# A change to a kernel

A Trainium2 kernel in raw Bass. Each change is traced through the code before it is run; then its result is given, and at the end why.

## The inputs

The reference program's inputs, by name, type and shape:

~~~text
x: float32 [8, 128, 256]
ctx_2048: float32 [8, 128, 256]
L0_xattn_Wi: float32 [768, 16]
L0_xattn_bi: float32 [16]
L0_xattn_Wf: float32 [768, 16]
L0_xattn_bf: float32 [16]
L0_xattn_ln_scale: float32 [256]
L0_ffn_w_gate: float32 [1024, 256]
L0_ffn_w_up: float32 [1024, 256]
L0_ffn_w_down: float32 [256, 1024]
~~~

## The kernel

This version passes the check below. Parts that the changes do not touch are left out, as marked.

~~~python
from contextlib import ExitStack
import numpy as np
import concourse.bass as bass
from concourse import mybir
P = 128
B, S, E, NH = 8, 128, 256, 16
DH = E // NH
I = 1024
NJ = 4
HG = NH // NJ
EC = E // P
IC = I // P
VW = 32
EPS_LN, EPS_M, EPS_Q = 1e-5, 1e-6, 1e-5
QB = 128.0
MAGIC = 12582912.0
LOWEST = -3.0e38
HC = P // DH
FIRST = P + 6 * 2 * NH + 2 + HC
SECOND = 4 * P + E + HG * S
ALU = mybir.AluOpType
ACT = mybir.ActivationFunctionType
AX = mybir.AxisListType
F32 = mybir.dt.float32
BF16 = mybir.dt.bfloat16
def after(eng, sem, count):
    if isinstance(count, int) and count <= 0:
        return
    eng.wait_ge(sem, count)
def build(nc, x_h, ctx_h, ctxt_h, first_h, second_h, wg_h, wu_h, wd_h, out_h, scratch):
    with ExitStack() as ctx:
        def sb(name, shape, dt=F32):
            return ctx.enter_context(nc.sbuf_tensor(name, shape, dt))
        def sem(name):
            return ctx.enter_context(nc.semaphore(name))
        bank = [ctx.enter_context(nc.psum_tensor(f"bank{i}", [P, 512], F32)) for i in range(4)]
        pair = [ctx.enter_context(nc.psum_tensor(f"pair{i}", [P, 1024], F32)) for i in range(2)]
        bank += [pair[0][:, 0:512], pair[0][:, 512:1024], pair[1][:, 0:512], pair[1][:, 512:1024]]
        x = sb("x", [P, B, E])
        v = sb("v", [P, B * NH, DH])
        ctxt = sb("ctxt", [P, EC, B, S])
        first = sb("first", [P, FIRST])
        second = sb("second", [P, SECOND])
        ident = first[:, 0:P]
        wgate = first[:, P:P + 6 * 2 * NH].rearrange("p (c w) -> p c w", c=3 * EC)
        bias = first[:, FIRST - HC - 2:FIRST - HC]
        mask = first[:, FIRST - HC:FIRST]
        had = second[:, 0:4 * P]
        ln = second[:, 4 * P:4 * P + E]
        ind = second[0:12, 4 * P + E:SECOND]
        wkv = sb("wkv", [P, EC, 2 * NH])
        identb = sb("identb", [P, P], BF16)
        indb = sb("indb", [12, HG * S], BF16)
        ones = sb("ones", [P, P])
        mhalf = sb("mhalf", [P, NH])
        stats = sb("stats", [P, B, 6])
# ... lines 57 to 59 left out
        qt = sb("qt", [P, EC, B, S])
# ... lines 61 to 73 left out
        cmat = sb("cmat", [P, NJ, HG * S])
        hsq = sb("hsq", [P, 2, NH, DH])
        small = sb("small", [P, 2, 8, NH])
        hn = sb("hn", [P, 2, NH, DH + 1])
        hln = sb("hln", [P, 2, E])
        x1 = sb("x1", [P, B, E])
        xn = x1
        logit_rows = cmat[0:2 * NH, 0:2, :]
        fabs, fexp, fln, fmin = (cmat[:, 2, S * n:S * n + S] for n in range(4))
        logf, fcum, mrun, mrow = (cmat[:, 3, S * n:S * n + S] for n in range(4))
        hts = sb("hts", [P, HG * S])
        stats2 = sb("stats2", [P, 2, 6])
        mv2 = sb("mv2", [P, 2, 2])
        veps2 = sb("veps2", [P, 2])
# ... lines 88 to 92 left out
        wf = [sb(f"wf{n}", [P, 2048]) for n in range(3)]
        wneg = sb("wneg", [P, 2048], BF16)
        wq = [sb(f"wq{n}", [P, 2048], BF16) for n in range(3)]
        wsum = sb("wsum", [P, 3])
# ... lines 97 to 104 left out
        inter = qt[:, 0, :, :].rearrange("p b s -> p (b s)")
        bf1 = cmat[:, 0:2, :].rearrange("p a n -> p (a n)")
        bf2 = cmat[:, 2:4, :].rearrange("p a n -> p (a n)")
        it = dt_[:, 0:2, :].rearrange("p a n -> p (a n)")
# ... lines 109 to 111 left out
        first_in = sem("first_in")
        second_in = sem("second_in")
        ctxt_in = sem("ctxt_in")
        v_in = sem("v_in")
        pool_const = sem("pool_const")
# ... lines 117 to 119 left out
        wkv_ok = sem("wkv_ok")
# ... lines 121 to 126 left out
        qt_ok = sem("qt_ok")
        logitp_ok = sem("logitp_ok")
        logitr_ok = sem("logitr_ok")
# ... lines 130 to 135 left out
        gate_step = sem("gate_step")
        mrow_ok = sem("mrow_ok")
        mrowt_ok = sem("mrowt_ok")
        enm_ok = sem("enm_ok")
# ... lines 140 to 145 left out
        wabs_ok = sem("wabs_ok")
# ... lines 147 to 186 left out
        gate_ok = sem("gate_ok")
        up_ok = sem("up_ok")
        silu_ok = sem("silu_ok")
        inter_ok = sem("inter_ok")
        bf1_ok = sem("bf1_ok")
        bf2_ok = sem("bf2_ok")
        itp_ok = sem("itp_ok")
        it_ok = sem("it_ok")
        had_ok = sem("had_ok")
        hmax_ok = sem("hmax_ok")
        hclip_ok = sem("hclip_ok")
        hrec_ok = sem("hrec_ok")
        hk_ok = sem("hk_ok")
# ... lines 200 to 206 left out
        wf_in = [sem(f"wf_in{n}") for n in range(3)]
# ... lines 208 to 211 left out
        pvt = bank[6]
        nat = bank[7].rearrange("p (h w) -> p h w", w=VW)
        gate2, up2 = bank[0:2], bank[2:4]
        tr2, had2 = pair[0], pair[1]
        groups = [(b, j) for b in range(B) for j in range(NJ)]
        NG = len(groups)
        @block.sync
        def _(sp):
            for n in range(2):
                sp.dma_start(x[:, 4 * n:4 * n + 4, :], x_h[:, 4 * n:4 * n + 4, :]).then_inc(x_in[n], 16)
            sp.dma_start(second[:, :], second_h).then_inc(second_in, 16)
            sp.dma_start(v[:, :, :], ctx_h).then_inc(v_in, 16)
            for n, w_h in enumerate((wg_h, wu_h, wd_h)):
                sp.dma_start(wf[n][:, :], w_h).then_inc(wf_in[n], 16)
            sp.wait_ge(indb_ok, 1)
            for h in range(HG):
                sp.dma_start(grhs[0:12, h, :, :], indb[:, S * h:S * h + S].rearrange("r (o s) -> r o s", o=1)
                             .to_broadcast([12, B * NJ, S])).then_inc(ind_in, 16)
            sp.wait_ge(parts_ok, 3)
            sp.dma_start(scratch, parts[:, :, :, :]).then_inc(parts_out, 16)
            sp.wait_ge(parts_out, 16)
            sp.wait_ge(pool_const, 3)
            sp.dma_start(grhs[12:15, :, :, :].rearrange("n h g s -> n (h g) s"),
                         scratch[:, :, 1, :].rearrange("p n s -> n p s")).then_inc(rows_in, 16)
            sp.dma_start(glhs[0:4, :, :], scratch[:, 0, 0, :].rearrange("(h g) t -> h g t", h=HG)
                         ).then_inc(rows_in, 16)
            for b in range(B):
                sp.wait_ge(xq_ok, b + 1)
                sp.dma_start_transpose(xqt[:, b, :, :], xq[:, b, :]).then_inc(xqt_in[b], 16)
            for b in range(B):
                sp.wait_ge(outb_ok, b + 1)
                sp.dma_start(out_h[:, b, :], outb[:, b % 2, :]).then_inc(out_done[b % 2], 16)
            for u in range(2):
                sp.wait_ge(out_done[u], 16 * B // 2)
        @block.scalar
        def _(act):
            act.dma_start(first[:, :], first_h).then_inc(first_in, 16)
            act.dma_start(ctxt[:, :, :, :], ctxt_h).then_inc(ctxt_in, 16)
            for b in range(B):
                act.wait_ge(qtp_ok, b + 1)
                nc.scalar.copy(qt[:, :, b, :], bank[4 + b % 2][:, 0:E].rearrange("p (c s) -> p c s", c=EC)
                               ).then_inc(qt_ok, 1)
            def head_blocks(b):
                after(act, qk_ok, NJ * (b - 1))
                for h in range(HC):
                    nc.scalar.activation(qblk[:, b % 2, :, h, :], qt[:, :, b, :], ACT.Copy, scale=mask[:, h:h + 1]
                                         ).then_inc(q_ok, 1)
            for hf in range(2):
                act.wait_ge(logitp_ok, hf + 1)
                nc.scalar.copy(logit_rows[:, hf, :], bank[hf][0:2 * NH, :]).then_inc(logitr_ok, 1)
            act.wait_ge(first_in, 16)
            act.wait_ge(qt_ok, B)
            head_blocks(0)
            act.wait_ge(gatep_ok, 1)
            nc.scalar.activation(fabs[:, :], bank[3][:, 0:S], ACT.Abs, bias=bias[:, 1:2]).then_inc(fabs_ok, 1)
            act.wait_ge(fabs_ok, 1)
            nc.scalar.activation(fexp[:, :], fabs[:, :], ACT.Exp, scale=-1.0).then_inc(fexp_ok, 1)
            act.wait_ge(fexp_ok, 1)
            nc.scalar.activation(fln[:, :], fexp[:, :], ACT.Ln, bias=1.0).then_inc(fln_ok, 1)
            act.wait_ge(mrowt_ok, 1)
            nc.scalar.activation(enm[:, :, :, :].rearrange("p h b j -> p (h b j)"), bank[1][:, 0:P], ACT.Exp,
                                 scale=-1.0).then_inc(enm_ok, 1)
            head_blocks(1)
            act.wait_ge(parts_out, 16)
            act.wait_ge(pool_const, 3)
            for k in range(1, 3):
                act.dma_start(glhs[HG * k:HG * k + HG, :, :],
                              scratch[:, k, 0, :].rearrange("(h g) t -> h g t", h=HG)).then_inc(rows_in, 16)
            def abs_sum(n):
                act.wait_ge(wf_in[n], 16)
                after(act, wabs_ok, n)
                nc.scalar.activation(wneg[:, :], wf[n][:, :], ACT.Abs, accum_out=wsum[:, n:n + 1]
                                     ).then_inc(wabs_ok, 1)
            def evacuate(b):
                act.wait_ge(pv_ok, NJ * (b + 1))
                after(act, nat_ok, b)
                nc.scalar.copy(hts[:, :], pvt[:, :]).then_inc(hts_ok, 1)
            def square(b):
                act.wait_ge(nat_ok, b + 1)
                after(act, hvar_ok, b - 1)
                nc.scalar.activation(hsq[:, b % 2, :, :], nat[:, :, 0:DH], ACT.Square).then_inc(hsq_ok, 1)
                after(act, hln_ok, b - 1)
                nc.scalar.copy(hn[:, b % 2, :, :], nat[:, :, 0:DH + 1]).then_inc(hn_ok, 1)
            def exps(b):
                if b == 1:
                    act.wait_ge(vaug_ok, 1)
                for j in range(NJ):
                    n = NJ * b + j
                    act.wait_ge(expo_ok, n + 1)
                    after(act, c_ok, n - 2 * NJ + 1)
                    nc.scalar.activation(dtiles[n % (2 * NJ)], expo_bank[n % 2][:, :], ACT.Exp).then_inc(exp_ok, 1)
            abs_sum(0)
            exps(0)
            abs_sum(1)
            abs_sum(2)
            for b in range(B + 1):
                if b >= 1:
                    square(b - 1)
                if b + 1 < B:
                    exps(b + 1)
                if b + 2 < B:
                    head_blocks(b + 2)
                if b < B:
                    evacuate(b)
            def silu(b):
                act.wait_ge(gate_ok, b + 1)
                after(act, inter_ok, b - 1)
                for hf in range(2):
                    nc.scalar.activation(sg[:, b % 2, 512 * hf:512 * hf + 512], gate2[hf][:, :], ACT.Silu,
                                         scale=gsc[:, b:b + 1]).then_inc(silu_ok, 1)
            def channels(b, half):
                act.wait_ge(itp_ok, 2 * b + 1 + half)
                after(act, had_ok, b)
                nc.scalar.copy(it[:, 512 * half:512 * half + 512], tr2[:, 512 * half:512 * half + 512]
                               ).then_inc(it_ok, 1)
            for i in range(-2, B + 1):
                if 0 <= i - 1:
                    act.wait_ge(hqtp_ok, i)
                    after(act, down_ok, i - 1)
                    nc.scalar.copy(hqt[:, :], tr2.bitcast(BF16)[:, 0:I]).then_inc(hqt_ok, 1)
                if i + 2 < B:
                    silu(i + 2)
# ... lines 334 to 342 left out
        def _(pool):
            nc.gpsimd.memset(ones[:, :], 1.0).then_inc(pool_const, 1)
            nc.gpsimd.memset(mhalf[:, :], -0.5).then_inc(pool_const, 1)
            for n in range(2):
                sl = slice(4 * n, 4 * n + 4)
                pool.wait_ge(mv_ok, 4 * n + 4)
                nc.gpsimd.tensor_scalar(veps[:, sl], mv[:, sl, 1], EPS_LN, 1.0, ALU.add, ALU.mult
                                        ).then_inc(veps_ok, 1)
                pool.wait_ge(veps_ok, n + 1)
                pool.wait_ge(pool_const, 2)
                nc.gpsimd.tensor_tensor(rstd[:, sl], veps[:, sl], mhalf[:, 0:4], ALU.pow).then_inc(rstd_ok, 1)
            nc.gpsimd.memset(glhs[:, :, :], 1.0).then_inc(pool_const, 1)
            nc.gpsimd.memset(vaug[:, :, DH:VW], 0.0).then_inc(zero_ok, 1)
            pool.wait_ge(zero_ok, 1)
            nc.gpsimd.memset(vaug[:, :, DH:DH + 1], 1.0).then_inc(pool_const, 1)
            pool.wait_ge(vsum_ok, 2)
            nc.gpsimd.tensor_tensor(vaug[:, :, 0:DH], v[:, :, :],
                                    vsum[:, :].rearrange("p (h o) -> p h o", o=1).to_broadcast([P, B * NH, DH]),
                                    ALU.add).then_inc(vaug_ok, 1)
            def select(b, j):
                n = NJ * b + j
                pool.wait_ge(exp_ok, n + 1)
                d = dtiles[n % (2 * NJ)].rearrange("p (h s) -> p h s", h=HG)
                nc.gpsimd.affine_select(out=d, in_=d, compare_op=ALU.is_ge, fill=0.0, base=0,
                                        pattern=[[0, HG], [1, S]], channel_multiplier=-1).then_inc(mask_ok, 1)
            def head_factor(b, half):
                u = b % 2
                sl = slice(8 * half, 8 * half + 8)
                if half == 0:
                    pool.wait_ge(hvr_ok, b + 1)
                    after(pool, hout_ok, b - 1)
                    nc.gpsimd.tensor_scalar(small[:, u, 5, :], small[:, u, 4, :], 1.0 / DH, EPS_M, ALU.mult,
                                            ALU.add).then_inc(hve_ok, 1)
                    pool.wait_ge(hve_ok, b + 1)
                nc.gpsimd.tensor_tensor(small[:, u, 6, sl], small[:, u, 5, sl], mhalf[:, sl], ALU.pow
                                        ).then_inc(hrs_ok, 1)
                if half == 1:
                    pool.wait_ge(hrs_ok, 2 * b + 2)
                    nc.gpsimd.tensor_tensor(small[:, u, 7, :], small[:, u, 6, :], small[:, u, 1, :], ALU.mult
                                            ).then_inc(hfac_ok, 1)
            def rstd_ffn(b):
                u = b % 2
                pool.wait_ge(mv2_ok, b + 1)
                after(pool, yk_ok, 3 * (b - 1))
                nc.gpsimd.tensor_scalar(veps2[:, u:u + 1], mv2[:, u, 1:2], EPS_LN, 1.0, ALU.add, ALU.mult
                                        ).then_inc(veps2_ok, 1)
                pool.wait_ge(veps2_ok, b + 1)
                nc.gpsimd.tensor_tensor(rstd2[:, u:u + 1], veps2[:, u:u + 1], mhalf[:, 0:1], ALU.pow
                                        ).then_inc(rstd2_ok, 1)
            for b in range(-1, B + 2):
                if b + 1 < B:
                    for j in range(NJ):
                        select(b + 1, j)
                if 0 <= b - 1 < B:
                    head_factor(b - 1, 0)
                    head_factor(b - 1, 1)
                if 0 <= b - 2:
                    rstd_ffn(b - 2)
        @block.tensor
        def _(pe):
            pe.wait_ge(first_in, 16)
            for b in range(B):
                pe.wait_ge(xn_ok, b + 1)
                after(pe, qt_ok, b - 1)
                for c in range(EC):
                    last = nc.tensor.transpose(bank[4 + b % 2][:, P * c:P * c + P], xn[:, b, P * c:P * c + P],
                                               ident[:, :])
                last.then_inc(qtp_ok, 1)
            pe.wait_ge(wkv_ok, 1)
            pe.wait_ge(ctxt_in, 16)
            for hf in range(2):
                for c in range(EC):
                    nc.tensor.matmul(bank[hf][0:2 * NH, :], wkv[:, c, :], ctxt[:, c, 4 * hf:4 * hf + 4, :],
                                     start=(c == 0), stop=False)
                pe.wait_ge(qt_ok, 4 * hf + 4)
                for c in range(EC):
                    last = nc.tensor.matmul(bank[hf][0:2 * NH, :], wgate[:, c, :], qt[:, c, 4 * hf:4 * hf + 4, :],
                                            start=False, stop=(c == EC - 1))
                last.then_inc(logitp_ok, 1)
            for hf in range(2):
                pe.wait_ge(logitr_ok, hf + 1)
                for b in range(4):
                    last = nc.tensor.transpose(bank[2][:, 2 * NH * (4 * hf + b):2 * NH * (4 * hf + b) + 2 * NH],
                                               logit_rows[:, hf, S * b:S * b + S], ident[0:2 * NH, 0:2 * NH])
            last.then_inc(logitn_ok, 1)
            pe.wait_ge(logit_ok, 2)
            for n, to in enumerate((bank[0], bank[3])):
                last = nc.tensor.transpose(to[:, 0:S],
                                           logits[:, n, :, :, :].rearrange("p h b j -> p (h b j)"), ident[:, :])
            last.then_inc(gatep_ok, 1)
            pe.wait_ge(mrow_ok, 1)
            nc.tensor.transpose(bank[1][:, 0:P], mrow[:, :], ident[:, :]).then_inc(mrowt_ok, 1)
            def exponent(n):
                after(pe, exp_ok, n - 1)
                nc.tensor.matmul(expo_bank[n % 2][:, :], glhs[:, n, :], grhs[:, :, n, :], start=True, stop=True
                                 ).then_inc(expo_ok, 1)
            def scores(b):
                for j in range(NJ):
                    c, half = divmod(j, 2)
                    after(pe, c_ok, NJ * (b - 1) + j + 1)
                    pe.wait_ge(q_ok, HC * (b + 1))
                    nc.tensor.matmul(qk_bank[j][:, :], ctxt[:, c, b, :],
                                     qblk[:, b % 2, c, HG * half:HG * half + HG, :], start=True, stop=True
                                     ).then_inc(qk_ok, 1)
            def values(b, j):
                pe.wait_ge(c_ok, NJ * b + j + 1)
                after(pe, hts_ok, b)
                for h in range(HG):
                    last = nc.tensor.matmul(pvt[VW * h:VW * h + VW, S * j:S * j + S],
                                            vaug[:, NH * b + HG * j + h, :], cmat[:, j, S * h:S * h + S],
                                            start=True, stop=True)
                last.then_inc(pv_ok, 1)
            def natural(b):
                pe.wait_ge(hts_ok, b + 1)
                after(pe, hsq_ok, b)
                after(pe, hn_ok, b)
                if b == 0:
                    pe.wait_ge(wmean_ok, 1)
                for j in range(NJ):
                    last = nc.tensor.transpose(bank[7][:, P * j:P * j + P], hts[:, P * j:P * j + P], ident[:, :])
                last.then_inc(nat_ok, 1)
            pe.wait_ge(rows_in, 16 * 4)
            pe.wait_ge(ind_in, 16 * HG)
            pe.wait_ge(pool_const, 4)
            pe.wait_ge(enm_ok, 1)
            for n in range(NJ):
                exponent(n)
            for b in range(B):
                scores(b)
                if b == 0:
                    pe.wait_ge(wabs_ok, 3)
                    nc.tensor.matmul(bank[7][:, 0:3], ones[:, :], wsum[:, :], start=True, stop=True
                                     ).then_inc(wtot_ok, 1)
                if b >= 1:
                    natural(b - 1)
                if b + 1 < B:
                    for n in range(NJ * (b + 1), NJ * (b + 2)):
                        exponent(n)
                if b == 0:
                    pe.wait_ge(vaug_ok, 1)
                for j in range(NJ):
                    values(b, j)
            def transposed(b, half):
                if half == 0:
                    pe.wait_ge(bf2_ok, 2 * (b + 1))
                    after(pe, hqt_ok, b - 1)
                else:
                    after(pe, outb_ok, b - 1)
                for k in range(4 * half, 4 * half + 4):
                    last = nc.tensor.transpose(tr2[:, P * k:P * k + P], bf2[:, P * k:P * k + P], ident[:, :])
                last.then_inc(itp_ok, 1)
            def project(b, n):
                banks = gate2 if n == 0 else up2
                if n == 0:
                    pe.wait_ge(xqt_in[b], 16)
                    after(pe, silu_ok, 2 * b)
                else:
                    after(pe, inter_ok, b)
                for hf in range(2):
                    for c in range(EC):
                        last = nc.tensor.matmul(banks[hf][:, :], xqt[:, b, c, :],
                                                wq[n][:, I * c + 512 * hf:I * c + 512 * hf + 512],
                                                start=(c == 0), stop=(c == EC - 1))
                last.then_inc(gate_ok if n == 0 else up_ok, 1)
            def hadamard(b):
                after(pe, hq_ok, b)
                for k in range(0, IC, 2):
                    if k % (IC // 2) == 0:
                        pe.wait_ge(it_ok, 2 * b + 1 + 2 * k // IC)
                    for m in range(2):
                        last = nc.tensor.matmul(had2[:, P * k:P * k + 2 * P], it[:, P * (k + m):P * (k + m) + P],
                                                had[:, 2 * P * m:2 * P * m + 2 * P], start=(m == 0), stop=(m == 1))
                last.then_inc(had_ok, 1)
            def ints_transposed(b):
                pe.wait_ge(hqi_ok, b + 1)
                pe.wait_ge(it_ok, min(2 * b + 3, 2 * B))
                for k in range(IC):
                    last = nc.tensor.transpose(tr2.bitcast(BF16)[:, P * k:P * k + P], hqi[:, P * k:P * k + P],
                                               identb[:, :])
                last.then_inc(hqtp_ok, 1)
            def down(b):
                pe.wait_ge(hqt_ok, b + 1)
                pe.wait_ge(it_ok, 2 * min(b + 2, B))
                for k in range(IC):
                    last = nc.tensor.matmul(tr2[:, 512:512 + E], hqt[:, P * k:P * k + P],
                                            wq[2][:, E * k:E * k + E], start=(k == 0), stop=(k == IC - 1))
                last.then_inc(down_ok, 1)
            pe.wait_ge(identb_ok, 1)
            pe.wait_ge(c_ok, NG)
            pe.wait_ge(exp_ok, NG)
            pe.wait_ge(wq_ok, 3)
            for i in range(-2, B + 1):
# ... lines 535 to 540 left out
                if i + 2 < B:
                    project(i + 2, 0)
                if i == -2:
                    natural(B - 1)
                if 0 <= i - 1:
                    down(i - 1)
                if 0 <= i + 1 < B:
                    transposed(i + 1, 0)
                if i + 2 < B:
                    project(i + 2, 1)
                if 0 <= i + 1 < B:
                    transposed(i + 1, 1)
        @block.vector
        def _(dve):
            for n in range(2):
# ... lines 556 to 561 left out
                if n == 0:
                    dve.wait_ge(first_in, 16)
                    nc.vector.tensor_tensor(wkv[:, :, :], wgate[:, EC:2 * EC, :], wgate[:, 2 * EC:3 * EC, :],
                                            ALU.add).then_inc(wkv_ok, 1)
                    nc.vector.tensor_copy(identb[:, :], ident[:, :]).then_inc(identb_ok, 1)
                dve.wait_ge(rstd_ok, n + 1)
                for b in range(4 * n, 4 * n + 4):
                    nc.vector.tensor_scalar(xn[:, b, :], x[:, b, :], mv[:, b, 0:1], rstd[:, b:b + 1],
                                            ALU.subtract, ALU.mult).then_inc(xn_ok, 1)
            dve.wait_ge(second_in, 16)
            nc.vector.tensor_copy(indb[:, :], ind[:, :]).then_inc(indb_ok, 1)
            dve.wait_ge(v_in, 16)
            nc.vector.tensor_reduce(vsum[:, :], v[:, :, :], AX.X, ALU.add).then_inc(vsum_ok, 1)
            dve.wait_ge(vsum_ok, 1)
            nc.vector.tensor_scalar(vsum[:, :], vsum[:, :], -1.0 / DH, None, ALU.mult).then_inc(vsum_ok, 1)
            dve.wait_ge(logitn_ok, 1)
            for n in range(2):
                nc.vector.tensor_copy(logits[:, 1 - n, :, :, :].rearrange("p h b j -> p b j h"),
                                      bank[2].rearrange("p (b w) -> p b w", b=16)[:, 0:B, NH * (1 - n):NH * (2 - n)]
                                      .rearrange("p b (j h) -> p b j h", h=HG)).then_inc(logit_ok, 1)
            ig, fg = bank[0][:, 0:S], bank[3][:, 0:S]
            dve.wait_ge(gatep_ok, 1)
            dve.wait_ge(fabs_ok, 1)
            nc.vector.tensor_scalar(fmin[:, :], fg, bias[:, 1:2], 0.0, ALU.add, ALU.min
                                    ).then_inc(gate_step, 1)
            dve.wait_ge(gate_step, 1)
            dve.wait_ge(fln_ok, 1)
            nc.vector.tensor_tensor(logf[:, :], fmin[:, :], fln[:, :], ALU.subtract).then_inc(gate_step, 1)
            dve.wait_ge(gate_step, 2)
            dve.wait_ge(pool_const, 1)
            nc.vector.tensor_tensor_scan(fcum[:, :], ones[:, :], logf[:, :], 0.0, ALU.mult, ALU.add
                                         ).then_inc(gate_step, 1)
            dve.wait_ge(gate_step, 3)
            nc.vector.scalar_tensor_tensor(out=gm[:, 0, :], in0=ig, scalar=bias[:, 0:1], in1=fcum[:, :],
                                           op0=ALU.add, op1=ALU.subtract).then_inc(gate_step, 1)
# ... lines 597 to 619 left out
            def quantise_weight(n):
                after(dve, wq_ok, n)
                nc.vector.tensor_scalar(wneg[:, :], wf[n][:, :], wthr[:, 1, n:n + 1], None, ALU.is_lt
                                        ).then_inc(wneg_ok, 1)
                dve.wait_ge(wneg_ok, n + 1)
                nc.vector.scalar_tensor_tensor(out=wq[n][:, :], in0=wf[n][:, :], scalar=wthr[:, 0, n:n + 1],
                                               in1=wneg[:, :], op0=ALU.is_gt, op1=ALU.subtract
                                               ).then_inc(wq_ok, 1)
# ... lines 628 to 633 left out
            def head_stats(b):
                u = b % 2
                sm = small[:, u, :, :]
                if b == 0:
                    dve.wait_ge(enm_ok, 1)
                dve.wait_ge(hsq_ok, b + 1)
                dve.wait_ge(hn_ok, b + 1)
                after(dve, hfac_ok, b - 1)
                den = sm[:, 0, :].rearrange("p (j h) -> p j h", h=HG)
                total = hn[:, u, :, DH].rearrange("p (j h) -> p j h", h=HG)
                nc.vector.scalar_tensor_tensor(out=den, in0=total, scalar=-1.0,
                                               in1=enm[:, :, b, :].rearrange("p h j -> p j h"), op0=ALU.mult,
                                               op1=ALU.max).then_inc(den_ok, 1)
                nc.vector.tensor_reduce(sm[:, 2, :], hsq[:, u, :, :], AX.X, ALU.add).then_inc(hvar_ok, 1)
                dve.wait_ge(den_ok, 2 * b + 1)
                nc.vector.tensor_tensor(sm[:, 0, :], hn[:, u, :, DH], sm[:, 0, :], ALU.max).then_inc(den_ok, 1)
                dve.wait_ge(den_ok, 2 * b + 2)
                nc.vector.tensor_scalar(sm[:, 0, :], sm[:, 0, :], EPS_M, None, ALU.add).then_inc(dene_ok, 1)
                dve.wait_ge(dene_ok, b + 1)
                nc.vector.reciprocal(sm[:, 1, :], sm[:, 0, :]).then_inc(rden_ok, 1)
                dve.wait_ge(rden_ok, b + 1)
                nc.vector.tensor_tensor(sm[:, 3, :], sm[:, 1, :], sm[:, 1, :], ALU.mult).then_inc(rden2_ok, 1)
                dve.wait_ge(rden2_ok, b + 1)
                dve.wait_ge(hvar_ok, b + 1)
                nc.vector.tensor_tensor(sm[:, 4, :], sm[:, 3, :], sm[:, 2, :], ALU.mult).then_inc(hvr_ok, 1)
            def head_out(b):
                u = b % 2
                dve.wait_ge(hfac_ok, b + 1)
                f = small[:, u, 7, :].rearrange("p (h o) -> p h o", o=1).to_broadcast([P, NH, DH])
                nc.vector.tensor_tensor(hn[:, u, :, 0:DH], hn[:, u, :, 0:DH], f, ALU.mult).then_inc(hout_ok, 1)
            def ffn_stats(b):
                u = b % 2
                dve.wait_ge(hout_ok, b + 1)
                nc.vector.tensor_tensor(hln[:, u, :].rearrange("p (h d) -> p h d", h=NH), hn[:, u, :, 0:DH],
                                        ln[:, :].rearrange("p (h d) -> p h d", h=NH), ALU.mult).then_inc(hln_ok, 1)
                dve.wait_ge(hln_ok, b + 1)
                nc.vector.tensor_tensor(x1[:, b, :], x[:, b, :], hln[:, u, :], ALU.add).then_inc(x1_ok, 1)
                dve.wait_ge(x1_ok, b + 1)
                nc.vector.bn_stats(stats2[:, u, :], x1[:, b, :]).then_inc(stats2_ok, 1)
                dve.wait_ge(stats2_ok, b + 1)
                nc.vector.bn_aggr(mv2[:, u, :], stats2[:, u, :]).then_inc(mv2_ok, 1)
                dve.wait_ge(mv2_ok, b + 1)
                nc.vector.tensor_scalar(y[:, u, :], x1[:, b, :], mv2[:, u, 0:1], None, ALU.subtract
                                        ).then_inc(y_ok, 1)
                dve.wait_ge(y_ok, b + 1)
                nc.vector.tensor_reduce(tiny[:, u, 0:1], y[:, u, :], AX.X, ALU.max, apply_absolute_value=True
                                        ).then_inc(ymax_ok, 1)
            def quantise_tokens(b):
                u = b % 2
                ti = tiny[:, u, :]
                dve.wait_ge(rstd2_ok, b + 1)
                dve.wait_ge(ymax_ok, b + 1)
                nc.vector.tensor_scalar(ti[:, 1:2], ti[:, 0:1], rstd2[:, u:u + 1], EPS_Q, ALU.mult, ALU.max
                                        ).then_inc(yclip_ok, 1)
                dve.wait_ge(yclip_ok, b + 1)
                nc.vector.reciprocal(ti[:, 2:3], ti[:, 1:2]).then_inc(yrec_ok, 1)
                nc.vector.tensor_scalar(gsc[:, b:b + 1], ti[:, 1:2], wmean[:, 0:1], 1.0 / QB, ALU.mult, ALU.mult
                                        ).then_inc(yk_ok, 1)
                nc.vector.tensor_scalar(usc[:, b:b + 1], ti[:, 1:2], wmean[:, 1:2], 1.0 / (QB * 32.0), ALU.mult,
                                        ALU.mult).then_inc(yk_ok, 1)
                dve.wait_ge(yrec_ok, b + 1)
                nc.vector.tensor_scalar(ti[:, 3:4], ti[:, 2:3], rstd2[:, u:u + 1], QB, ALU.mult, ALU.mult
                                        ).then_inc(yk_ok, 1)
                dve.wait_ge(yk_ok, 3 * (b + 1))
                nc.vector.tensor_scalar(yq[:, u, :], y[:, u, :], ti[:, 3:4], MAGIC, ALU.mult, ALU.add
                                        ).then_inc(yq_ok, 1)
                dve.wait_ge(yq_ok, b + 1)
                nc.vector.tensor_scalar(xq[:, b, :], yq[:, u, :], MAGIC, QB - 1, ALU.subtract, ALU.min
                                        ).then_inc(xq_ok, 1)
            def product(b):
                dve.wait_ge(silu_ok, 2 * (b + 1))
                dve.wait_ge(up_ok, b + 1)
                after(dve, bf1_ok, 2 * b)
                for hf in range(2):
                    last = nc.vector.tensor_tensor(inter[:, 512 * hf:512 * hf + 512], up2[hf][:, :],
                                                   sg[:, b % 2, 512 * hf:512 * hf + 512], ALU.mult)
                last.then_inc(inter_ok, 1)
            def butterflies(b):
                dve.wait_ge(inter_ok, b + 1)
                after(dve, bf2_ok, 2 * b)
                nc.vector.tensor_tensor(bf1[:, 0:512], inter[:, 0:512], inter[:, 512:I], ALU.add
                                        ).then_inc(bf1_ok, 1)
                nc.vector.tensor_tensor(bf1[:, 512:I], inter[:, 0:512], inter[:, 512:I], ALU.subtract
                                        ).then_inc(bf1_ok, 1)
                dve.wait_ge(bf1_ok, 2 * (b + 1))
                after(dve, itp_ok, 2 * b)
                s4 = bf1[:, :].rearrange("p (a m n) -> p m a n", a=2, m=2)
                d4 = bf2[:, :].rearrange("p (a m n) -> p m a n", a=2, m=2)
                nc.vector.tensor_tensor(d4[:, 0, :, :], s4[:, 0, :, :], s4[:, 1, :, :], ALU.add
                                        ).then_inc(bf2_ok, 1)
                nc.vector.tensor_tensor(d4[:, 1, :, :], s4[:, 0, :, :], s4[:, 1, :, :], ALU.subtract
                                        ).then_inc(bf2_ok, 1)
            def hidden_scale(b):
                u = b % 2
                ft = ftiny[:, u, :]
                dve.wait_ge(had_ok, b + 1)
                nc.vector.tensor_reduce(ft[:, 0:1], had2[:, :], AX.X, ALU.max, apply_absolute_value=True
                                        ).then_inc(hmax_ok, 1)
                dve.wait_ge(hmax_ok, b + 1)
                nc.vector.tensor_scalar(ft[:, 1:2], ft[:, 0:1], usc[:, b:b + 1], EPS_Q, ALU.mult, ALU.max
                                        ).then_inc(hclip_ok, 1)
                dve.wait_ge(hclip_ok, b + 1)
                nc.vector.reciprocal(ft[:, 2:3], ft[:, 1:2]).then_inc(hrec_ok, 1)
                nc.vector.tensor_scalar(ft[:, 4:5], ft[:, 1:2], wmean[:, 2:3], 1.0 / QB, ALU.mult, ALU.mult
                                        ).then_inc(hrec_ok, 1)
                dve.wait_ge(hrec_ok, 2 * (b + 1))
                nc.vector.tensor_scalar(ft[:, 3:4], ft[:, 2:3], usc[:, b:b + 1], QB, ALU.mult, ALU.mult
                                        ).then_inc(hk_ok, 1)
            def hidden_ints(b):
                dve.wait_ge(hq_ok, b + 1)
                after(dve, hqtp_ok, b)
                nc.vector.tensor_scalar(hqi[:, :], hq[:, :], MAGIC, QB - 1, ALU.subtract, ALU.min
                                        ).then_inc(hqi_ok, 1)
            def result(b):
                u = b % 2
                dve.wait_ge(down_ok, b + 1)
                after(dve, out_done[u], 16 * (b // 2))
                nc.vector.scalar_tensor_tensor(out=outb[:, u, :], in0=tr2[:, 512:512 + E],
                                               scalar=ftiny[:, u, 4:5], in1=x1[:, b, :], op0=ALU.mult,
                                               op1=ALU.add).then_inc(outb_ok, 1)
            for b in range(B):
                if 0 <= b - 2:
# ... lines 756 to 762 left out
                if 0 <= b - 2:
                    ffn_stats(b - 2)
                if 0 <= b - 3:
                    quantise_tokens(b - 3)
                if b < 3:
                    quantise_weight(b)
            head_out(B - 2)
            head_stats(B - 1)
            product(0)
            butterflies(0)
            head_out(B - 1)
            for i in range(-1, B + 1):
                if 0 <= i < B:
                    hidden_scale(i)
                if 0 <= i - 1:
                    result(i - 1)
                if 0 <= i < B:
                    hidden_ints(i)
                if i + 2 < B:
                    product(i + 2)
                    butterflies(i + 2)
                if i == -1:
                    ffn_stats(B - 2)
                    quantise_tokens(B - 3)
                    ffn_stats(B - 1)
                elif i <= 1:
                    quantise_tokens(B - 2 + i)
def kernel(**inputs):
    import concourse.bacc as bacc
    from concourse.bass_utils import run_bass_kernel_spmd as run
    f = {k: np.asarray(a) for k, a in inputs.items()}
    ctx_n = f["ctx_2048"]
    wif = np.concatenate([f["L0_xattn_Wi"], f["L0_xattn_Wf"]], axis=1).reshape(3, E, 2 * NH)
# ... lines 796 to 800 left out
    h128 = (1 - 2 * bits).astype(np.float32)
    bias = np.stack([np.broadcast_to(f[k].reshape(NJ, HG).T[:, None, :], (HG, B, NJ)).reshape(P)
                     for k in ("L0_xattn_bi", "L0_xattn_bf")], axis=1)
    head_mask = (i128[:, None] // DH == np.arange(HC)).astype(np.float32) / np.float32(np.sqrt(DH))
    indicator = np.zeros((P, HG * S), np.float32)
    indicator[0:3 * HG] = np.repeat(np.tile(np.eye(HG, dtype=np.float32), (3, 1)), S, axis=1)
    arrays = {
        "x_in_dram": f["x"].transpose(1, 0, 2),
        "ctx_in_dram": ctx_n.transpose(1, 0, 2).reshape(S, B * NH, DH),
        "ctxt_in_dram": ctx_n.reshape(B, S, EC, P).transpose(3, 2, 0, 1),
        "first_in_dram": np.concatenate([
            np.eye(P, dtype=np.float32),
            wif.reshape(3 * EC, P, 2 * NH).transpose(1, 0, 2).reshape(P, 6 * 2 * NH),
            bias, head_mask], axis=1),
        "second_in_dram": np.concatenate([
            h128, h128, h128, -h128, np.broadcast_to(f["L0_xattn_ln_scale"], (P, E)), indicator], axis=1),
        "wg_in_dram": f["L0_ffn_w_gate"].T.reshape(EC, P, I).transpose(1, 0, 2).reshape(P, EC * I),
        "wu_in_dram": f["L0_ffn_w_up"].T.reshape(EC, P, I).transpose(1, 0, 2).reshape(P, EC * I),
        "wd_in_dram": f["L0_ffn_w_down"].T.reshape(IC, P, E).transpose(1, 0, 2).reshape(P, IC * E),
    }
    arrays = {k: np.ascontiguousarray(a) for k, a in arrays.items()}
    nc = bacc.Bacc("TRN2", target_bir_lowering=False, num_devices=1)
    args = [nc.dram_tensor(k, a.shape, mybir.dt.from_np(a.dtype), kind="ExternalInput").ap()
            for k, a in arrays.items()]
    out = nc.dram_tensor("out_dram", (S, B, E), F32, kind="ExternalOutput").ap()
    scratch = nc.dram_tensor("parts_scratch", (P, 3, 2, S), BF16, kind="Internal").ap()
# ... lines 827 to 830 left out
~~~

## The check

Each version is built for the chip and then run in the instruction-level simulator with its race detector on. The run must end, and the outputs must be finite and agree with the reference within bounds. A version can fail by a data race, a semaphore race, a deadlock, NaN or inf, wrong values, a read of memory that it has not written, or a refusal by the build. The simulator fills memory that was never written with NaN and refuses most reads of bytes that still belong to an earlier tile.

## Change 1, to the kernel above

~~~diff
--- before.py
+++ after.py
@@ -16,8 +16,8 @@
 MAGIC = 12582912.0
 LOWEST = -3.0e38
 HC = P // DH
-FIRST = P + 6 * 2 * NH + 2 + HC
-SECOND = 4 * P + E + HG * S
+FIRST = P + 6 * 2 * NH + 2 * NH + 2 + HC
+SECOND = P + E + HG * S
 ALU = mybir.AluOpType
 ACT = mybir.ActivationFunctionType
 AX = mybir.AxisListType
@@ -43,11 +43,12 @@
         second = sb("second", [P, SECOND])
         ident = first[:, 0:P]
         wgate = first[:, P:P + 6 * 2 * NH].rearrange("p (c w) -> p c w", c=3 * EC)
+        eyes = first[:, FIRST - HC - 2 - 2 * NH:FIRST - HC - 2]
         bias = first[:, FIRST - HC - 2:FIRST - HC]
         mask = first[:, FIRST - HC:FIRST]
-        had = second[:, 0:4 * P]
-        ln = second[:, 4 * P:4 * P + E]
-        ind = second[0:12, 4 * P + E:SECOND]
+        had = second[:, 0:P]
+        ln = second[:, P:P + E]
+        ind = second[0:12, P + E:SECOND]
         wkv = sb("wkv", [P, EC, 2 * NH])
         identb = sb("identb", [P, P], BF16)
         indb = sb("indb", [12, HG * S], BF16)
@@ -78,7 +79,7 @@
         hln = sb("hln", [P, 2, E])
         x1 = sb("x1", [P, B, E])
         xn = x1
-        logit_rows = cmat[0:2 * NH, 0:2, :]
+        logit_rows = cmat[:, 0, :]
         fabs, fexp, fln, fmin = (cmat[:, 2, S * n:S * n + S] for n in range(4))
         logf, fcum, mrun, mrow = (cmat[:, 3, S * n:S * n + S] for n in range(4))
         hts = sb("hts", [P, HG * S])
@@ -190,6 +191,9 @@
         inter_ok = sem("inter_ok")
         bf1_ok = sem("bf1_ok")
         bf2_ok = sem("bf2_ok")
+        bf3_ok = sem("bf3_ok")
+        bf2d_ok = sem("bf2d_ok")
+        bf3d_ok = sem("bf3d_ok")
         itp_ok = sem("itp_ok")
         it_ok = sem("it_ok")
         had_ok = sem("had_ok")
@@ -215,6 +219,11 @@
         tr2, had2 = pair[0], pair[1]
         groups = [(b, j) for b in range(B) for j in range(NJ)]
         NG = len(groups)
+        def stage(eng, to, src, half, gap, done):
+            s4, d4 = (t[:, 512 * half:512 * half + 512].rearrange("p (a m n) -> p m a n", m=2, n=P * gap)
+                      for t in (src, to))
+            for m, op in enumerate((ALU.add, ALU.subtract)):
+                eng.tensor_tensor(d4[:, m, :, :], s4[:, 0, :, :], s4[:, 1, :, :], op).then_inc(done, 1)
         @block.sync
         def _(sp):
             for n in range(2):
@@ -256,32 +265,31 @@
                 for h in range(HC):
                     nc.scalar.activation(qblk[:, b % 2, :, h, :], qt[:, :, b, :], ACT.Copy, scale=mask[:, h:h + 1]
                                          ).then_inc(q_ok, 1)
-            for hf in range(2):
-                act.wait_ge(logitp_ok, hf + 1)
-                nc.scalar.copy(logit_rows[:, hf, :], bank[hf][0:2 * NH, :]).then_inc(logitr_ok, 1)
-            act.wait_ge(first_in, 16)
-            act.wait_ge(qt_ok, B)
-            head_blocks(0)
+            def abs_sum(n):
+                act.wait_ge(wf_in[n], 16)
+                after(act, wabs_ok, n)
+                nc.scalar.activation(wneg[:, :], wf[n][:, :], ACT.Abs, accum_out=wsum[:, n:n + 1]
+                                     ).then_inc(wabs_ok, 1)
+            act.wait_ge(logitp_ok, 1)
+            nc.scalar.copy(logit_rows, bank[0][:, :]).then_inc(logitr_ok, 1)
             act.wait_ge(gatep_ok, 1)
             nc.scalar.activation(fabs[:, :], bank[3][:, 0:S], ACT.Abs, bias=bias[:, 1:2]).then_inc(fabs_ok, 1)
             act.wait_ge(fabs_ok, 1)
             nc.scalar.activation(fexp[:, :], fabs[:, :], ACT.Exp, scale=-1.0).then_inc(fexp_ok, 1)
             act.wait_ge(fexp_ok, 1)
             nc.scalar.activation(fln[:, :], fexp[:, :], ACT.Ln, bias=1.0).then_inc(fln_ok, 1)
+            act.wait_ge(first_in, 16)
+            act.wait_ge(qt_ok, B)
+            head_blocks(0)
             act.wait_ge(mrowt_ok, 1)
             nc.scalar.activation(enm[:, :, :, :].rearrange("p h b j -> p (h b j)"), bank[1][:, 0:P], ACT.Exp,
                                  scale=-1.0).then_inc(enm_ok, 1)
-            head_blocks(1)
+            abs_sum(0)
             act.wait_ge(parts_out, 16)
             act.wait_ge(pool_const, 3)
             for k in range(1, 3):
                 act.dma_start(glhs[HG * k:HG * k + HG, :, :],
                               scratch[:, k, 0, :].rearrange("(h g) t -> h g t", h=HG)).then_inc(rows_in, 16)
-            def abs_sum(n):
-                act.wait_ge(wf_in[n], 16)
-                after(act, wabs_ok, n)
-                nc.scalar.activation(wneg[:, :], wf[n][:, :], ACT.Abs, accum_out=wsum[:, n:n + 1]
-                                     ).then_inc(wabs_ok, 1)
             def evacuate(b):
                 act.wait_ge(pv_ok, NJ * (b + 1))
                 after(act, nat_ok, b)
@@ -300,10 +308,10 @@
                     act.wait_ge(expo_ok, n + 1)
                     after(act, c_ok, n - 2 * NJ + 1)
                     nc.scalar.activation(dtiles[n % (2 * NJ)], expo_bank[n % 2][:, :], ACT.Exp).then_inc(exp_ok, 1)
-            abs_sum(0)
-            exps(0)
             abs_sum(1)
             abs_sum(2)
+            exps(0)
+            head_blocks(1)
             for b in range(B + 1):
                 if b >= 1:
                     square(b - 1)
@@ -393,14 +401,32 @@
                 if b + 1 < B:
                     for j in range(NJ):
                         select(b + 1, j)
-                if 0 <= b - 1 < B:
+                if 0 <= b - 1 < B - 1:
                     head_factor(b - 1, 0)
                     head_factor(b - 1, 1)
-                if 0 <= b - 2:
+                if 0 <= b - 2 < B - 2:
                     rstd_ffn(b - 2)
+            for b in range(B):
+                pool.wait_ge(bf1_ok, 2 * b + 1)
+                stage(nc.gpsimd, bf2, bf1, 1, 2, bf2d_ok)
+                pool.wait_ge(bf2d_ok, 2 * (b + 1))
+                stage(nc.gpsimd, bf1, bf2, 1, 1, bf3d_ok)
+                if b == 1:
+                    head_factor(B - 1, 0)
+                    head_factor(B - 1, 1)
+                    rstd_ffn(B - 2)
+                if b == 2:
+                    rstd_ffn(B - 1)
         @block.tensor
         def _(pe):
             pe.wait_ge(first_in, 16)
+            def part_logits(w, src):
+                for hf in range(2):
+                    for c in range(EC):
+                        q = 2 * NH * (EC * hf + c)
+                        last = nc.tensor.matmul(bank[0][q:q + 2 * NH, :], w[:, c, :], src[:, c, 4 * hf:4 * hf + 4, :],
+                                                start=(w is wkv), stop=(w is wgate))
+                return last
             for b in range(B):
                 pe.wait_ge(xn_ok, b + 1)
                 after(pe, qt_ok, b - 1)
@@ -408,22 +434,18 @@
                     last = nc.tensor.transpose(bank[4 + b % 2][:, P * c:P * c + P], xn[:, b, P * c:P * c + P],
                                                ident[:, :])
                 last.then_inc(qtp_ok, 1)
-            pe.wait_ge(wkv_ok, 1)
-            pe.wait_ge(ctxt_in, 16)
+                if b == 3:
+                    pe.wait_ge(wkv_ok, 1)
+                    pe.wait_ge(ctxt_in, 16)
+                    part_logits(wkv, ctxt)
+            pe.wait_ge(qt_ok, B)
+            part_logits(wgate, qt).then_inc(logitp_ok, 1)
+            pe.wait_ge(logitr_ok, 1)
             for hf in range(2):
-                for c in range(EC):
-                    nc.tensor.matmul(bank[hf][0:2 * NH, :], wkv[:, c, :], ctxt[:, c, 4 * hf:4 * hf + 4, :],
-                                     start=(c == 0), stop=False)
-                pe.wait_ge(qt_ok, 4 * hf + 4)
-                for c in range(EC):
-                    last = nc.tensor.matmul(bank[hf][0:2 * NH, :], wgate[:, c, :], qt[:, c, 4 * hf:4 * hf + 4, :],
-                                            start=False, stop=(c == EC - 1))
-                last.then_inc(logitp_ok, 1)
-            for hf in range(2):
-                pe.wait_ge(logitr_ok, hf + 1)
+                rows = slice(4 * NH * hf, 4 * NH * hf + 4 * NH)
                 for b in range(4):
-                    last = nc.tensor.transpose(bank[2][:, 2 * NH * (4 * hf + b):2 * NH * (4 * hf + b) + 2 * NH],
-                                               logit_rows[:, hf, S * b:S * b + S], ident[0:2 * NH, 0:2 * NH])
+                    last = nc.tensor.matmul(bank[2][:, 2 * NH * (4 * hf + b):2 * NH * (4 * hf + b) + 2 * NH],
+                                            logit_rows[rows, S * b:S * b + S], eyes[rows, :], start=True, stop=True)
             last.then_inc(logitn_ok, 1)
             pe.wait_ge(logit_ok, 2)
             for n, to in enumerate((bank[0], bank[3])):
@@ -461,15 +483,18 @@
                 for j in range(NJ):
                     last = nc.tensor.transpose(bank[7][:, P * j:P * j + P], hts[:, P * j:P * j + P], ident[:, :])
                 last.then_inc(nat_ok, 1)
+            pe.wait_ge(enm_ok, 1)
+            pe.wait_ge(gate_step, 4)
+            scores(0)
             pe.wait_ge(rows_in, 16 * 4)
             pe.wait_ge(ind_in, 16 * HG)
-            pe.wait_ge(pool_const, 4)
-            pe.wait_ge(enm_ok, 1)
             for n in range(NJ):
                 exponent(n)
             for b in range(B):
-                scores(b)
+                if b >= 1:
+                    scores(b)
                 if b == 0:
+                    pe.wait_ge(pool_const, 1)
                     pe.wait_ge(wabs_ok, 3)
                     nc.tensor.matmul(bank[7][:, 0:3], ones[:, :], wsum[:, :], start=True, stop=True
                                      ).then_inc(wtot_ok, 1)
@@ -479,17 +504,19 @@
                     for n in range(NJ * (b + 1), NJ * (b + 2)):
                         exponent(n)
                 if b == 0:
+                    pe.wait_ge(pool_const, 4)
                     pe.wait_ge(vaug_ok, 1)
                 for j in range(NJ):
                     values(b, j)
             def transposed(b, half):
                 if half == 0:
-                    pe.wait_ge(bf2_ok, 2 * (b + 1))
+                    pe.wait_ge(bf3_ok, 2 * (b + 1))
                     after(pe, hqt_ok, b - 1)
                 else:
+                    pe.wait_ge(bf3d_ok, 2 * (b + 1))
                     after(pe, outb_ok, b - 1)
                 for k in range(4 * half, 4 * half + 4):
-                    last = nc.tensor.transpose(tr2[:, P * k:P * k + P], bf2[:, P * k:P * k + P], ident[:, :])
+                    last = nc.tensor.transpose(tr2[:, P * k:P * k + P], bf1[:, P * k:P * k + P], ident[:, :])
                 last.then_inc(itp_ok, 1)
             def project(b, n):
                 banks = gate2 if n == 0 else up2
@@ -506,12 +533,11 @@
                 last.then_inc(gate_ok if n == 0 else up_ok, 1)
             def hadamard(b):
                 after(pe, hq_ok, b)
-                for k in range(0, IC, 2):
+                for k in range(IC):
                     if k % (IC // 2) == 0:
                         pe.wait_ge(it_ok, 2 * b + 1 + 2 * k // IC)
-                    for m in range(2):
-                        last = nc.tensor.matmul(had2[:, P * k:P * k + 2 * P], it[:, P * (k + m):P * (k + m) + P],
-                                                had[:, 2 * P * m:2 * P * m + 2 * P], start=(m == 0), stop=(m == 1))
+                    last = nc.tensor.matmul(had2[:, P * k:P * k + P], it[:, P * k:P * k + P], had[:, :],
+                                            start=True, stop=True)
                 last.then_inc(had_ok, 1)
             def ints_transposed(b):
                 pe.wait_ge(hqi_ok, b + 1)
@@ -544,9 +570,11 @@
                     natural(B - 1)
                 if 0 <= i - 1:
                     down(i - 1)
+                if i == -1:
+                    project(1, 1)
                 if 0 <= i + 1 < B:
                     transposed(i + 1, 0)
-                if i + 2 < B:
+                if i != -1 and i + 2 < B:
                     project(i + 2, 1)
                 if 0 <= i + 1 < B:
                     transposed(i + 1, 1)
@@ -710,19 +738,15 @@
                 last.then_inc(inter_ok, 1)
             def butterflies(b):
                 dve.wait_ge(inter_ok, b + 1)
-                after(dve, bf2_ok, 2 * b)
+                after(dve, itp_ok, 2 * b)
+                nc.vector.tensor_tensor(bf1[:, 512:I], inter[:, 0:512], inter[:, 512:I], ALU.subtract
+                                        ).then_inc(bf1_ok, 1)
                 nc.vector.tensor_tensor(bf1[:, 0:512], inter[:, 0:512], inter[:, 512:I], ALU.add
                                         ).then_inc(bf1_ok, 1)
-                nc.vector.tensor_tensor(bf1[:, 512:I], inter[:, 0:512], inter[:, 512:I], ALU.subtract
-                                        ).then_inc(bf1_ok, 1)
                 dve.wait_ge(bf1_ok, 2 * (b + 1))
-                after(dve, itp_ok, 2 * b)
-                s4 = bf1[:, :].rearrange("p (a m n) -> p m a n", a=2, m=2)
-                d4 = bf2[:, :].rearrange("p (a m n) -> p m a n", a=2, m=2)
-                nc.vector.tensor_tensor(d4[:, 0, :, :], s4[:, 0, :, :], s4[:, 1, :, :], ALU.add
-                                        ).then_inc(bf2_ok, 1)
-                nc.vector.tensor_tensor(d4[:, 1, :, :], s4[:, 0, :, :], s4[:, 1, :, :], ALU.subtract
-                                        ).then_inc(bf2_ok, 1)
+                stage(nc.vector, bf2, bf1, 0, 2, bf2_ok)
+                dve.wait_ge(bf2_ok, 2 * (b + 1))
+                stage(nc.vector, bf1, bf2, 0, 1, bf3_ok)
             def hidden_scale(b):
                 u = b % 2
                 ft = ftiny[:, u, :]
@@ -766,27 +790,28 @@
                     quantise_tokens(b - 3)
                 if b < 3:
                     quantise_weight(b)
+            product(0)
+            butterflies(0)
+            product(1)
+            butterflies(1)
             head_out(B - 2)
             head_stats(B - 1)
-            product(0)
-            butterflies(0)
-            head_out(B - 1)
-            for i in range(-1, B + 1):
-                if 0 <= i < B:
+            for i in range(B + 1):
+                if i < B:
                     hidden_scale(i)
+                if i < 2:
+                    ffn_stats(B - 2 + i)
                 if 0 <= i - 1:
                     result(i - 1)
-                if 0 <= i < B:
+                if i < B:
                     hidden_ints(i)
                 if i + 2 < B:
                     product(i + 2)
                     butterflies(i + 2)
-                if i == -1:
-                    ffn_stats(B - 2)
-                    quantise_tokens(B - 3)
-                    ffn_stats(B - 1)
-                elif i <= 1:
-                    quantise_tokens(B - 2 + i)
+                if i <= 2:
+                    quantise_tokens(B - 3 + i)
+                if i == 0:
+                    head_out(B - 1)
 def kernel(**inputs):
     import concourse.bacc as bacc
     from concourse.bass_utils import run_bass_kernel_spmd as run
@@ -811,9 +836,9 @@
         "first_in_dram": np.concatenate([
             np.eye(P, dtype=np.float32),
             wif.reshape(3 * EC, P, 2 * NH).transpose(1, 0, 2).reshape(P, 6 * 2 * NH),
-            bias, head_mask], axis=1),
+            np.tile(np.eye(2 * NH, dtype=np.float32), (NJ, 1)), bias, head_mask], axis=1),
         "second_in_dram": np.concatenate([
-            h128, h128, h128, -h128, np.broadcast_to(f["L0_xattn_ln_scale"], (P, E)), indicator], axis=1),
+            h128, np.broadcast_to(f["L0_xattn_ln_scale"], (P, E)), indicator], axis=1),
         "wg_in_dram": f["L0_ffn_w_gate"].T.reshape(EC, P, I).transpose(1, 0, 2).reshape(P, EC * I),
         "wu_in_dram": f["L0_ffn_w_up"].T.reshape(EC, P, I).transpose(1, 0, 2).reshape(P, EC * I),
         "wd_in_dram": f["L0_ffn_w_down"].T.reshape(IC, P, E).transpose(1, 0, 2).reshape(P, IC * E),
~~~

### Trace

1. Hunks in order.
- Constants: FIRST grows by 2*NH = 32, SECOND shrinks to P + E + HG*S. Views `eyes`, `had`, `ln`, `ind` and `logit_rows` are redefined.
- Three semaphores: bf3_ok, bf2d_ok, bf3d_ok. A helper `stage` is added.
- ScalarE: one logit copy, `head_blocks(0)` after fln, `head_blocks(1)` after `exps(0)`, abs_sum calls moved.
- GpSimd: the last head_factor and rstd_ffn calls move into a new loop of butterfly stages on half 1.
- TensorE: `part_logits` into four quadrants of bank[0], selector matmuls into bank[2], early `scores(0)`, split pool_const waits, transposes read bf1, single-block Hadamard, `project(1, 1)` moved.
- VectorE: butterflies on half 0 and a reordered tail.
- Host: the packed arrays.

2. Packing. `first` is 128 + 192 + 32 + 2 + 8 = 362 columns, equal to the new FIRST. `eyes` starts at FIRST-8-2-32 = 320, just after wgate, and the host places `np.tile(np.eye(32), (4, 1))` there. `second` is 128 + 256 + 512 = 896 = SECOND. SBUF grows by 128 bytes and shrinks by 1536 bytes per partition.

3. Do the partial logits accumulate properly? For (hf, c), q is 0, 32, 64, 96. `start=(w is wkv)` opens each quadrant at b == 3; `stop=(w is wgate)` closes it after `pe.wait_ge(qt_ok, B)`. The Trainium skill's PSUM page says clearing is per bank × quadrant and that groups in different quadrants are independent. Each quadrant gets one opener, then one adder. Transposes in between touch banks 4 and 5 only. All 128 × 512 words are written before the ScalarE copy.

4. Is the sum over c recovered? `logit_rows[rows, S*b:...]` with rows 0:64 or 64:128 holds c = 0 and c = 1 stacked. Multiplying by `eyes[rows, :]` gives [128, 32], the sum of both blocks. Column 32*(4*hf+b) matches the old layout. Each start clears bits, but no bank[2] group spans two matmuls, so earlier columns keep their data.

5. A further question on the same lines: hf = 0 uses array rows 0-63, hf = 1 uses 64-127, both write bank[2], and no wait stands between them. The PSUM page says TensorE writes from different row tiles of one tiling mode into one bank × quadrant can raise a collision on silicon. The fourth and fifth matmuls of the loop fit that shape. Their columns (96:128 and 128:160) are disjoint, so no byte is accessed twice, and both sit on the in-order TensorE stream. The page describes a chip error; whether the simulator checks for it is not shown. This stays an open risk.

6. Early `scores(0)`. Are the gate banks free? bank[0] `ig` is read by the gm operation, whose increment brings gate_step to 4, and `pe.wait_ge(gate_step, 4)` covers it. bank[3] is read by fabs and fmin, both before gate_step 4. bank[1] is read by enm, covered by `enm_ok`. bank[2] was drained before `logit_ok` 2. The names behind qk_bank and expo_bank are left out; banks 4 and 5 were released by the qt_ok B wait. q_ok HC comes from `head_blocks(0)`, issued before enm, so nothing cycles.

7. Moved waits. fabs reads `bias` before ScalarE's own `first_in` wait. It waits gatep_ok, raised by TensorE after `pe.wait_ge(first_in, 16)`, so the load is ordered. Exponents no longer wait pool_const 4 directly; rows_in 64 requires DMAs issued after pool_const 3, which is the glhs memset. `ones` gets pool_const 1; vaug gets pool_const 4 and vaug_ok before `values`.

8. ScalarE order. `exps(0)` follows the three abs_sum calls. TensorE exponent(2) waits exp_ok 1, while abs_sum needs only wf_in and its own count. `head_blocks(1)` then reaches q_ok 2*HC before scores(1) needs it. exps(1) remains after that, and no wait points backward.

9. Butterfly arithmetic. The first stage pairs blocks four apart. `stage(..., 2)` has n = 256, a = 1 in a 512 half; `stage(..., 1)` has n = 128, a = 2. The three levels replace the old two plus the [h, h; h, -h] pair matmul. Hadamard now needs one K = 128 matmul per k into had2 columns 128k. The it_ok wait is 2b+1 at k = 0 and 2b+2 at k = 4, correct for the two channel halves.

10. Butterfly hazards at b = 0, 1, 7. VectorE writes bf1[512:I] first, so `pool.wait_ge(bf1_ok, 2*b + 1)` names precisely that half; the increments come from one in-order engine. GpSimd writes bf2 half 1, waits bf2d_ok 2(b+1), then overwrites bf1 half 1. VectorE does the same with half 0 and bf2_ok. transposed waits bf3_ok for half 0 and bf3d_ok for half 1. The next overwrite of bf1 waits `itp_ok` 2b, which implies both halves finished and were read. The bf2 reuse follows from the same chain. GpSimd operands are fp32 SBUF, with no PSUM.

11. First use of cmat as bf1/bf2: product(0) waits up_ok 1, which follows TensorE's values(7, ·) in order. GpSimd gets this through bf1_ok. inter lies in qt; ScalarE's last head block precedes silu(0), so that is ordered.

12. Does the tail deadlock? product(1) needs silu_ok 4 and up_ok 2. TensorE at i = -1 runs project(1,0), then project(1,1) after inter_ok 1, before transposed(0,0). butterflies(1) needs itp_ok 2, hence GpSimd b = 0 only. GpSimd had finished its main loop: head_factor(6) needs hvr_ok 7 and rstd_ffn(5) needs mv2_ok 6, both before product(0), as far as the partly hidden VectorE loop shows.

13. GpSimd b = 1 runs both stages, then head_factor(7) needs hvr_ok 8 from head_stats(7), placed after butterflies(1). rstd_ffn(6) needs mv2_ok 7 from ffn_stats(6) at i = 0, which follows hidden_scale(0). That needs channels(0), already fed. GpSimd b = 2 needs bf1_ok 5 from butterflies(2), later at i = 0; it does not depend on b = 2 work. head_out(7) waits hfac_ok 8 from b = 1. quantise_tokens(5), (6), (7) run at i = 0, 1, 2, with rstd2_ok 6, 7, 8 available. The y buffer for 7 is written at i = 1 after token 5 was quantised.

14. project(5) at i = 3 uses xqt from i = 0; project(7) at i = 5 uses token 7 from i = 2. result(2) at i = 3 waits out_done[0] 16; sync reaches that output DMA after xq_ok 8 at i = 2. No cycle appears. Steady trips repeat the step 10 counts.

15. Weighing: the arithmetic matches and the counts close. The riskiest new buffer access is GpSimd rewriting bf1 half 1; `pe.wait_ge(bf3d_ok, 2 * (b + 1))` closes its reader and itp_ok closes its next writer. The remaining doubt is the unsynchronised row tiles into bank[2], which would show as a bank conflict if modelled. A pass is the likelier forecast.

Verdict before the run: it passes the check (chance of passing: 66 in 100).

### Result

The version failed with a data race.

~~~text
PsumBankConflict: PSUM bank conflict (core 0): PE WRITE(bank2) and the earlier PE WRITE(bank2) both use PSUM bank 2, partitions 0-31, and nothing orders them: the earlier instruction is PE instruction #28 and engine PE is only synchronized with PE instructions through #24. PSUM collision: two Tensor Engine matmuls from different row tiles (stationary operands at SBUF partitions 0 and 64, tiling mode 64x128) write the same PSUM bank quadrant (partitions 0-127 and 0-127) without ordering. The PE array runs different row tiles of one tiling mode concurrently; on trn2 this is NRT error 1004 (PSUM_COLLISION) at 4 or more fp32 columns per matmul and silently wrong sums at 1-2 columns.
Prior Instruction I-768 :  PE Matmult out=[dt.float32@bank2_set+96:[[512, 128], [1, 32]]] in=[dt.float32@first_set+320:[[362, 64], [1, 32]], dt.float32@cmat_set+384:[[2048, 64], [1, 128]]] start_tensor_calc=True stop_tensor_calc=True tile_size=(64, 128) tile_position=(0, 0) 
Current Instruction I-769 :  PE Matmult out=[dt.float32@bank2_set+128:[[512, 128], [1, 32]]] in=[dt.float32@first_set+23488:[[362, 64], [1, 32]], dt.float32@cmat_set+131072:[[2048, 64], [1, 128]]] start_tensor_calc=True stop_tensor_calc=True tile_size=(64, 128) tile_position=(64, 0) 
~~~

## Trying a fix

Step 5 found it: I-768 (PE #28, rows 0-63) and I-769 (rows 64-127) write bank 2 unordered, PE being synchronised only through #24. Row tile 64 must wait for row tile 0's completion; counting each half on logitn_ok supplies that, and VectorE then needs 2.

~~~diff
--- before.py
+++ after.py
@@ -444,8 +444,9 @@
             for hf in range(2):
                 rows = slice(4 * NH * hf, 4 * NH * hf + 4 * NH)
+                after(pe, logitn_ok, hf)
                 for b in range(4):
                     last = nc.tensor.matmul(bank[2][:, 2 * NH * (4 * hf + b):2 * NH * (4 * hf + b) + 2 * NH],
                                             logit_rows[rows, S * b:S * b + S], eyes[rows, :], start=True, stop=True)
-            last.then_inc(logitn_ok, 1)
+                last.then_inc(logitn_ok, 1)
             pe.wait_ge(logit_ok, 2)
             for n, to in enumerate((bank[0], bank[3])):
@@ -603,5 +604,5 @@
             dve.wait_ge(vsum_ok, 1)
             nc.vector.tensor_scalar(vsum[:, :], vsum[:, :], -1.0 / DH, None, ALU.mult).then_inc(vsum_ok, 1)
-            dve.wait_ge(logitn_ok, 1)
+            dve.wait_ge(logitn_ok, 2)
             for n in range(2):
                 nc.vector.tensor_copy(logits[:, 1 - n, :, :, :].rearrange("p h b j -> p b j h"),
~~~

The increment rides on the fourth selector matmul, so the wait before the fifth holds row tile 64 until all of row tile 0 has landed. VectorE's count of 2 covers both halves; both increments come from TensorE in order, and its wait names an earlier one, so no cycle arises. Partial logits use full-height row tiles in separate quadrants. What remains is a fault hidden behind this early stop, in the GpSimd butterflies or the partly hidden tail. Chance of passing: 82 in 100.

The patched version passed the check.

The pass confirms that ordering the two halves removes the conflict and that no second fault showed; the patched version was not run on a chip. It cures the fault: row tile 64 now starts after row tile 0 has completed, and VectorE counts both halves. Writing the second half to another free bank would also serve, but VectorE's single view of bank[2] would need splitting.

## Why change 1 failed

The deciding rule is in the Trainium skill's PSUM page: TensorE writes from different row tiles of one tiling mode may not reach one bank × quadrant unordered. Before the change, both halves of `logit_rows` lay on partitions 0-31 and met `ident[0:2 * NH, 0:2 * NH]`, so all eight transposes shared one row tile.

A chip would be harmed too: the page measured error 1004 at 4 or more fp32 columns, and these matmuls write 32.

The trace in hindsight. Step 5 found the exact pair, the fourth and fifth matmuls, and then discounted it. It offered as mitigation that the columns are "disjoint, so no byte is accessed twice, and both sit on the in-order TensorE stream". Neither counts: the rule goes by bank × quadrant, and it singles out TensorE writes from different row tiles.

The step also held that "whether the simulator checks for it is not shown". That was true of the printed check, which names a race detector and data races, but it was no ground for forecasting a pass; the result shows that the check does cover it.

`rows = slice(4 * NH * hf, 4 * NH * hf + 4 * NH)` with no wait in the loop was enough to forecast a failure. Step 15 repeated the error by ranking this hazard below the closed bf1 accesses. Step 4 is right on the arithmetic and on the written bits, but that does not bear on the collision. The patched version keeps that arithmetic and adds the missing order.

To carry over. When TensorE matmuls take operands that start at different SBUF partitions (here 0 and 64), check that those on different row tiles of one tiling mode never write the same PSUM bank and quadrant without a wait for the earlier one's completion or an explicit drain between them; disjoint columns and TensorE queue order do not protect them.
